# Rescheduling of the layer-norm preparation and weight quantization inside the attention pipeline, with x loads one batch earlier, a relocated idle PSUM ring slot and one more peeled batch

A Trainium2 kernel in raw Bass, reviewed for correctness before it was run.

## The reference

~~~python
import numpy as np
import jax
import jax.numpy as jnp
def _softmax(x, axis=-1):
    return jax.nn.softmax(x, axis=axis)
def _gelu(x):
    return jax.nn.gelu(x, approximate=True)
def _silu(x):
    return jax.nn.silu(x)
def _sigmoid(x):
    return jax.nn.sigmoid(x)
def _layernorm(x, axis=-1, eps=1e-05):
    m = jnp.mean(x, axis=axis, keepdims=True)
    v = jnp.var(x, axis=axis, keepdims=True)
    return (x - m) / jnp.sqrt(v + eps)
def _scatter_add(tgt, idx, src, axis=0):
    return tgt.at[idx].add(src)
def _segment_sum(src, seg, n):
    return jax.ops.segment_sum(src, seg, n)
kernel_name = 'mk_seq_preln_d1_jaxref_r4_537309'
def setup_inputs(seed: int=0):
    np.random.seed(seed)
    _w = jnp.asarray
    def _L0_attn_setup():
        import jax, jax.numpy as jnp
        import numpy as np
        B, T, E, H = (2, 512, 256, 16)
        D = E // H
        key = jax.random.key(seed)
        k = jax.random.split(key, 6)
        return {'x': jax.random.normal(k[0], (B, T, E), dtype=jnp.float32), 'w_att_val': jax.random.normal(k[1], (H, D, D), dtype=jnp.float32) * (6.0 / D) ** 0.5, 'wv_w': jax.random.normal(k[2], (E, E), dtype=jnp.float32) * E ** (-0.5), 'wv_b': jnp.zeros((E,), dtype=jnp.float32), 'out_w': jax.random.normal(k[3], (E, E), dtype=jnp.float32) * E ** (-0.5), 'out_b': jnp.zeros((E,), dtype=jnp.float32)}
    _L0_attn_in = _L0_attn_setup()
    def _L0_ffn_setup():
        import jax, jax.numpy as jnp
        import numpy as np
        BLOCK = 16
        _GRID = jnp.array([0.0, 0.5, 1.0, 1.5, 2.0, 3.0, 4.0, 6.0], dtype=jnp.float32)
        _MID = jnp.array([0.25, 0.75, 1.25, 1.75, 2.5, 3.5, 5.0], dtype=jnp.float32)
        def fp4_quant_dequant(x):
            shape = x.shape
            xb = x.reshape(shape[:-1] + (shape[-1] // BLOCK, BLOCK))
            scale = jnp.max(jnp.abs(xb), axis=-1, keepdims=True) / 6.0
            scale = jnp.maximum(scale, jnp.float32(1e-12))
            xn = xb / scale
            idx = jnp.searchsorted(_MID, jnp.abs(xn))
            q = _GRID[idx] * jnp.sign(xn) * scale
            return q.reshape(shape)
        def fp4_linear(x, w):
            xq = fp4_quant_dequant(x)
            wq = fp4_quant_dequant(w)
            return jnp.einsum('bsk,nk->bsn', xq, wq)
        key = jax.random.key(seed)
        k1, k2, k3, k4 = jax.random.split(key, 4)
        H, I = (256, 704)
        x = jax.random.normal(k1, (4, 1024, H), dtype=jnp.float32)
        w_gate = jax.random.normal(k2, (I, H), dtype=jnp.float32) * 0.02
        w_up = jax.random.normal(k3, (I, H), dtype=jnp.float32) * 0.02
        w_down = jax.random.normal(k4, (H, I), dtype=jnp.float32) * 0.02
        return {'x': x, 'w_gate': w_gate, 'w_up': w_up, 'w_down': w_down}
    _L0_ffn_in = _L0_ffn_setup()
    _d = {'L0_attn_x': _L0_attn_in['x'], 'L0_attn_w_att_val': _L0_attn_in['w_att_val'], 'L0_attn_wv_w': _L0_attn_in['wv_w'], 'L0_attn_wv_b': _L0_attn_in['wv_b'], 'L0_attn_out_w': _L0_attn_in['out_w'], 'L0_attn_out_b': _L0_attn_in['out_b'], 'L0_ffn_w_gate': _L0_ffn_in['w_gate'], 'L0_ffn_w_up': _L0_ffn_in['w_up'], 'L0_ffn_w_down': _L0_ffn_in['w_down']}
    _x0 = _d['L0_attn_x']
    _d['L0_attn_x'] = jax.random.normal(jax.random.fold_in(jax.random.key(seed), 1), (16, 512, 256), dtype=_x0.dtype)
    del _x0
    return _d
def reference(L0_attn_x, L0_attn_w_att_val, L0_attn_wv_w, L0_attn_wv_b, L0_attn_out_w, L0_attn_out_b, L0_ffn_w_gate, L0_ffn_w_up, L0_ffn_w_down):
    def _L0_attn_ref(x, w_att_val, wv_w, wv_b, out_w, out_b):
        import jax, jax.numpy as jnp
        import numpy as np
        B, T, E, H = (2, 512, 256, 16)
        D = E // H
        b, t, e = x.shape
        h, d, _ = w_att_val.shape
        x_h = x.reshape(b, t, h, d).transpose(0, 2, 1, 3)
        xw = jnp.einsum('bhtd,hde->bhte', x_h, w_att_val)
        att = jnp.einsum('bhte,bhse->bhts', xw, x_h) / jnp.sqrt(jnp.asarray(d, x.dtype))
        att = jax.nn.softmax(att, axis=-1)
        vx = x @ wv_w.T + wv_b
        vx = vx.reshape(b, t, h, d).transpose(0, 2, 1, 3)
        o = jnp.einsum('bhts,bhsd->bhtd', att, vx)
        o = o.transpose(0, 2, 1, 3).reshape(b, t, e)
        return o @ out_w.T + out_b
    def _L0_ffn_ref(x, w_gate, w_up, w_down):
        import jax, jax.numpy as jnp
        import numpy as np
        BLOCK = 16
        _GRID = jnp.array([0.0, 0.5, 1.0, 1.5, 2.0, 3.0, 4.0, 6.0], dtype=jnp.float32)
        _MID = jnp.array([0.25, 0.75, 1.25, 1.75, 2.5, 3.5, 5.0], dtype=jnp.float32)
        def fp4_quant_dequant(x):
            shape = x.shape
            xb = x.reshape(shape[:-1] + (shape[-1] // BLOCK, BLOCK))
            scale = jnp.max(jnp.abs(xb), axis=-1, keepdims=True) / 6.0
            scale = jnp.maximum(scale, jnp.float32(1e-12))
            xn = xb / scale
            idx = jnp.searchsorted(_MID, jnp.abs(xn))
            q = _GRID[idx] * jnp.sign(xn) * scale
            return q.reshape(shape)
        def fp4_linear(x, w):
            xq = fp4_quant_dequant(x)
            wq = fp4_quant_dequant(w)
            return jnp.einsum('bsk,nk->bsn', xq, wq)
        gate = fp4_linear(x, w_gate)
        y = fp4_linear(x, w_up)
        h = jax.nn.silu(gate) * y
        return fp4_linear(h, w_down)
    x = L0_attn_x
    x = x + _L0_attn_ref(_layernorm(x, axis=-1), L0_attn_w_att_val, L0_attn_wv_w, L0_attn_wv_b, L0_attn_out_w, L0_attn_out_b)
    x = x + _L0_ffn_ref(_layernorm(x, axis=-1), L0_ffn_w_gate, L0_ffn_w_up, L0_ffn_w_down)
    return x
_drawn_inputs = setup_inputs
def setup_inputs(seed=0):
    import zlib
    import numpy as np
    out = dict(_drawn_inputs(seed))
    spreads = {'L0_attn_wv_b': (0.0, 0.1), 'L0_attn_out_b': (0.0, 0.1)}
    factors = {}
    for name, (base, spread) in spreads.items():
        noise = np.random.default_rng([zlib.crc32(name.encode()), seed]).standard_normal(out[name].shape)
        drawn = base * np.exp(spread * noise) if base else spread * noise
        out[name] = jnp.asarray(drawn.astype(out[name].dtype))
    for name, factor in factors.items():
        out[name] = (out[name] * factor).astype(out[name].dtype)
    return out
~~~

## The kernel before

This version passed the check below.

Parts that the change does not touch are left out, as marked.

~~~python
import concourse.bass as bass
from concourse import mybir
from contextlib import ExitStack
F32 = mybir.dt.float32
F32R = mybir.dt.float32r
ALU = mybir.AluOpType
ACT = mybir.ActivationFunctionType
AX = mybir.AxisListType
P = 128
B, T, E = 16, 512, 256
H, D = 16, 16
I = 704
TT = T // P
TILES = B * TT
HALVES = E // P
HH = H // HALVES
QUAD = 4
QUADS = H // QUAD
PAIRS = 2
ROWS = 2
BLK = 16
VW = 32
KM = 4 * D
STORES = (4 + 2) * 16
SLABS = 2 * I // P * HALVES + HALVES * ((I + P - 1) // P)
UNIT = 3
UNITS = B - 2
FK = [(k * P, min(P, I - k * P)) for k in range((I + P - 1) // P)]
CH = I // 2
SHIFT_MIN = 2.0 ** 22 + 2
TIE_DOWN = 1.0 - 2.0 ** -22
SCALE_MIN = 1e-12
EPS = 1e-5
# ... lines 34 to 44 left out
def rounds(eng, body, first, loop, last, unroll=2):
    for n in range(first, unroll * loop[0]):
        body(n, n % 2)
    with eng.Fori(*loop) as b:
        for u in range(unroll):
            body(unroll * b + u, u % 2)
    for n in range(unroll * loop[1], last):
        body(n, n % 2)
def build(nc, x, w_att, wv_w, wv_b, out_w, out_b, w_gate, w_up, w_down, out):
    def dram(name, shape, dt):
        return nc.dram_tensor(name, shape, dt, kind="Internal").ap()
    x_rows = dram("x_rows", [B, HALVES, 4, D, HH, T], F32)
    q_rows = dram("q_rows", [B, HALVES, 2, D, HH, T], F32)
    max_rows = dram("max_rows", [B * QUADS, 2 * QUAD * TT, TT, 32], F32)
    slabs = dram("slabs", [UNITS * UNIT + 4, P, P], F32)
    slabs_kept = dram("slabs_kept", [UNITS * UNIT, P, P], F32)
    whole = ExitStack()
    with whole:
        def sb(name, shape, dt=F32, ctx=whole):
            return ctx.enter_context(nc.sbuf_tensor(name, shape, dt))
        x_all = sb("x_all", [P, TILES, E])
        ident = sb("ident", [P, P])
        xn = sb("xn", [P, TT, E])
        splits = sb("splits", [P, 4, HALVES, T], F32R)
        out_T = sb("out_T", [P, HALVES, E])
        out_bias = sb("out_bias", [P, E])
        minus_half = sb("minus_half", [P, TT])
# ... lines 72 to 76 left out
        sems = {n: whole.enter_context(nc.semaphore(n)) for n in
                ("bn_done", "mv_done", "rstd_base", "rstd_done", "xn_done", "xh_done", "qh_done",
                 "stored0", "stored1", *(f"stack_loaded{g}" for g in range(QUADS)))}
        with ExitStack() as prep:
            tiles = dict(
                qw_cols=sb("qw_cols", [P, HALVES, P], F32, prep),
# ... lines 83 to 104 left out
def load_stacks(sp, b, g, x_stack, q_stack, x_rows, q_rows, stored, stack_loaded):
    a, h0 = g * QUAD // HH, g * QUAD % HH
    sp.wait_ge(stored[a], STORES * (b + 1))
    for m in range(ROWS):
        h = h0 + PAIRS * m
        src = x_rows[bass.ds(b, 1), a, :, :, h:h + PAIRS, :]
        sp.dma_start(row_tile(x_stack[g], m).bitcast(F32),
                     src.rearrange("o k d h t -> (o k d) h t")).then_inc(stack_loaded[g], 16)
        src = q_rows[bass.ds(b, 1), a, :, :, h:h + PAIRS, :]
        for k in range(2):
            sp.dma_start(row_tile(q_stack[g], m)[2 * D * k:2 * D * k + 2 * D, :, :].bitcast(F32),
                         src.rearrange("o k d h t -> (o k d) h t")).then_inc(stack_loaded[g], 16)
def first_block(nc, ctx, x, w_att, wv_w, wv_b, out_w, out_b,
                xn, splits, v_dense, stats, mean_var, rstd, minus_half, eps, ident, x_all, out_T, out_bias,
                x_rows, q_rows, sems, qw_cols, vw_T, v_bias, q_stack, x_stack):
    def sb(name, shape, dt=F32):
        return ctx.enter_context(nc.sbuf_tensor(name, shape, dt))
    def pb(name, shape):
        return ctx.enter_context(nc.psum_tensor(name, shape, F32))
    def sem(name):
        return ctx.enter_context(nc.semaphore(name))
# ... lines 126 to 147 left out
    TURNS = [([vw_dh[:, n, a * P:(a + 1) * P] for a in range(HALVES) for n in range(HALVES)],
# ... lines 149 to 151 left out
    with nc.Block() as block:
        @block.sync
        def _(sp):
            def load_x(at, n, loaded):
                sp.dma_start(x_all[:, at * TT:(at + n) * TT, :],
                             x[at:at + n].rearrange("b (s p) e -> p (b s) e", p=P)).then_inc(loaded, 16)
            def store(a, dst, rows):
                for k, t in enumerate(rows):
# ... lines 160 to 197 left out
        def _(act):
# ... lines 199 to 217 left out
            for a in range(HALVES):
                act.wait_ge(q_made, a + 1)
                act.activation(qh[:, a, :], q_bank[a][:, :], ACT.Copy, scale=D ** -0.5).then_inc(qh_done, 1)
            move(1)
        @block.tensor
# ... lines 223 to 249 left out
        def _(dve):
            def statistics(d):
                wait(dve, mv_done, TT * d)
                for s in range(TT):
                    dve.bn_stats(stats[:, s, :], x_all[:, d * TT + s:d * TT + s + 1, :]).then_inc(bn_done, 1)
            def aggregate(d):
                dve.wait_ge(bn_done, TT * (d + 1))
                wait(dve, xn_done, TT * d)
                for s in range(TT):
# ... lines 259 to 297 left out
def attention_block(nc, ctx, x, max_rows, w_gate, w_up, w_down, slabs, slabs_kept,
# ... lines 299 to 301 left out
    def sb(name, shape, dt=F32):
        return ctx.enter_context(nc.sbuf_tensor(name, shape, dt))
    def pb(name, shape):
        return ctx.enter_context(nc.psum_tensor(name, shape, F32))
    def sem(name):
        return ctx.enter_context(nc.semaphore(name))
# ... lines 308 to 335 left out
    STACK = ROWS * 3 * 16
# ... lines 337 to 343 left out
    misc_ready, kept_used, sum_used, recip_done = (
        sem(n) for n in ("misc_ready", "kept_used", "sum_used", "recip_done"))
    w_copied, w_loaded, w_stored = sem("w_copied"), sem("w_loaded"), sem("w_stored")
    w_peak, w_scaled, w_inverted, w_tied, w_in_units, w_magnified, w_shifted, w_unshifted, w_quantized = (
        sem(n) for n in ("w_peak", "w_scaled", "w_inverted", "w_tied", "w_in_units", "w_magnified",
                         "w_shifted", "w_unshifted", "w_quantized"))
    LAST = B * QUADS - 1
    IN_STEP = {(0, 1): ("x0", "rows3"), (0, 3): ("q0", "x1", "turn0"), (1, 1): ("weights", "rows0"), (1, 3): ("v0", "turn1"),
               (2, 1): ("q1", "rows1"), (2, 3): ("proj0",), (3, 1): ("v1",), (3, 3): ("proj1", "rows2")}
    ALL = [kind for kinds in IN_STEP.values() for kind in kinds]
    PREPARE = ("x0", "q0", "x1", "q1", "v0", "v1")
    FINISH = ("rows3", "turn0", "turn1", "proj0", "proj1")
    BY_ACT = [kind for kind in ALL if kind[0] in "xqw" or kind[:4] == "turn"]
    BY_DVE = [kind for kind in ALL if kind not in BY_ACT]
    TILES_IN_RING = []
    for g in range(QUADS):
        for j in range(TT):
            TILES_IN_RING += [("max", g, QUAD * j + k) for k in range(QUAD)]
            if j % 2 == 0:
                TILES_IN_RING.append(("pv", g, j // 2))
            else:
                TILES_IN_RING += IN_STEP[g, j]
    TILES_IN_RING += [None] * (-len(TILES_IN_RING) % len(ring))
    AT = {tile: n for n, tile in enumerate(TILES_IN_RING) if tile}
    def bank(tile):
        return ring[AT[tile] % len(ring)]
    def stands(kind, b):
        if not isinstance(b, int):
            return True
        if b < 0 or b > B:
            return False
        return {0: kind not in FINISH and kind != "weights", B - 1: kind not in PREPARE and kind != "weights",
                B: kind in FINISH}.get(b, True)
    def use(kind, b, kinds=ALL):
        order = [k for k in kinds if stands(k, b)]
        if isinstance(b, int):
            before = sum(stands(k, n) for n in range(b) for k in kinds)
        else:
            before = len(kinds) * b - sum(not stands(k, 0) for k in kinds)
        return before + order.index(kind)
    def uses_before(b, kinds):
        if isinstance(b, int):
            return sum(stands(k, n) for n in range(b) for k in kinds)
        return len(kinds) * b - sum(not stands(k, 0) for k in kinds)
    def in_ring(tile, b):
        if tile is None:
            return False
        if isinstance(tile, str):
# ... lines 392 to 405 left out
    def room(tiles, b):
        counts, sample = {}, {}
        for tile in tiles:
            n, c, probe = AT[tile], b, b if isinstance(b, int) else 2
            while True:
                n -= len(ring)
                if n < 0:
                    n, c, probe = n + len(TILES_IN_RING), c - 1, probe - 1
                if isinstance(b, int) and c < -1:
                    break
                if in_ring(TILES_IN_RING[n], c):
                    semaphore, count = emptied(TILES_IN_RING[n], c)
                    size = emptied(TILES_IN_RING[n], probe)[1]
                    if semaphore not in counts or size > sample[semaphore]:
                        counts[semaphore], sample[semaphore] = count, size
                    break
        return list(counts.items())
    def prepared(c):
        return not isinstance(c, int) or c < B
    def quantizing(b):
        return not isinstance(b, int) or b < UNITS
    STATS = [(1, 0), (1, 1), (1, 2), (2, 0)]
    AGGREGATE = (2, 1)
    WEIGHTS = {(1, 0): "peak", (1, 1): "scale", (1, 2): "invert", (2, 0): "shift", (2, 1): "unshift"}
    POOL_STEP = {(0, 0): ("maxima", "values0", "halves", "x0"), (0, 1): ("values1",), (0, 3): ("values2",),
                 (1, 0): ("maxima", "q0", "values3"), (1, 1): ("halves", "x1"),
                 (1, 2): ("tie", "units"), (2, 0): ("maxima",),
                 (2, 1): ("halves",), (2, 2): ("deviation", "quantized"), (2, 3): ("q1",), (3, 0): ("maxima", "normal0"),
                 (3, 1): ("halves", "normal1"), (3, 2): ("normal2",), (3, 3): ("normal3",)}
    ZEROED = 2
    POOL_SET = ZEROED + 3 + ROWS + 2 * QUADS
    COPIES = 14
    def head_of(place):
        return 2 * (place % ROWS) + place // ROWS
    with nc.Block() as block:
        @block.gpsimd
        def _(pool):
            def fill(n, at, value):
                wait(pool, pool_set, n)
                pool.memset(at, value).then_inc(pool_set, 1)
                return n + 1
            def set_up():
                n = 0
                for u in range(2):
# ... lines 450 to 459 left out
                return n
            def deviation(d):
                pool.wait_ge(mv_done, TT * (d + 1))
                wait(pool, xn_done, TT * d)
# ... lines 464 to 476 left out
            def ready_values(b, g, first):
# ... lines 478 to 483 left out
                at = x_all[:, bass.ds(i, 1), :].rearrange("p o e -> p (o e)")
                pool.tensor_tensor(at, at, out_bias[:, :], ALU.add).then_inc(bias_added, 1)
                pool.tensor_copy(v[g][:, :, :, 0:D], v_dense[:, :, g * QUAD * D:(g + 1) * QUAD * D]
                                 .rearrange("p s (h d) -> p s h d", d=D)).then_inc(v_spread, 1)
# ... lines 488 to 492 left out
            def split(kind, b):
# ... lines 494 to 498 left out
                pool.wait_ge(stored[a], STORES * (b + 1))
                pool.tensor_tensor(high[:, a, :], at[:, :], one[:, :].broadcast_to([P, T]), ALU.mult).then_inc(high_done, 1)
                pool.wait_ge(high_done, HALVES * (b + 1) + a + 1)
                pool.tensor_tensor(low[:, a, :], at[:, :], high[:, a, :].bitcast(F32), ALU.subtract)\
                    .then_inc(low_done, 1)
            def normalize(d, s):
                if s == 0:
                    pool.wait_ge(rstd_done, d + 1)
                    pool.wait_ge(misc_ready, use("x1", d - 2) + 1)
                else:
                    pool.wait_ge(xn_done, TT * d + s)
# ... lines 510 to 516 left out
            def weights(task, b):
                if task == "tie":
                    pool.wait_ge(w_peak, b + 1)
                    pool.tensor_tensor(w_raw[:, :], w_raw[:, :], tie_down[:, :].broadcast_to([P, UNIT * P]), ALU.mult).then_inc(w_tied, 1)
                elif task == "units":
                    pool.wait_ge(w_tied, b + 1)
# ... lines 523 to 525 left out
                else:
                    pool.wait_ge(w_unshifted, b + 1)
                    pool.tensor_tensor(blocks(w_level[:, :]), blocks(w_units[:, :]), spread(w_scale[:, :], BLK),
                                       ALU.mult).then_inc(w_quantized, 1)
            def batch(b):
                first = isinstance(b, int) and b == 0
                last = isinstance(b, int) and b == B - 1
                for g in range(QUADS):
                    for j in range(TT):
                        for task in POOL_STEP.get((g, j), ()):
                            if task == "maxima":
                                if not (last and g == 3):
                                    split_maxima(QUADS * b + g + 1, (g + 1) % QUADS, first and g == 0)
                            elif task[:6] == "values":
                                ready_values(b, int(task[6]), first)
                            elif task == "halves":
                                if not (first and g == 0):
                                    add_halves(QUADS * b + g - 1, (g - 1) % QUADS)
                            elif task in ("tie", "units", "quantized"):
                                if quantizing(b):
                                    weights(task, b)
                            elif task == "deviation":
                                if prepared(b + 2):
                                    deviation(b + 2)
                            elif task[:6] == "normal":
                                if prepared(b + 2):
                                    normalize(b + 2, int(task[6]))
                            elif prepared(b + 1):
                                split(task, b)
            pool.memset(w_turned[:, :], 0.0).then_inc(w_stored, 16)
            pool.wait_ge(pool_set, set_up())
            split_maxima(0, 0, True)
            batch(0)
            with pool.Fori(1, B - 2) as b:
                batch(b)
            batch(B - 2)
            batch(B - 1)
            add_halves(LAST, QUADS - 1)
        @block.sync
        def _(sp):
            def store(c, a, dst, name, rows):
                sp.wait_ge(x_low if name[0] == "x" else q_low, HALVES * (c - 1) + a + 1)
                for k, t in enumerate(rows):
                    sp.dma_start(dst[bass.ds(c, 1), a, k].rearrange("o d h t -> (o d h) t"),
                                 t[:, a, :].bitcast(F32)).then_inc(stored[a], 16)
            def store_half(c, a):
                store(c, a, x_rows, f"x{a}", (xh, xl, xl, xh))
                store(c, a, q_rows, f"q{a}", (qh, ql))
            def batch(b):
                last = isinstance(b, int) and b == B - 1
                for g in range(QUADS):
                    i = QUADS * b + g
                    if not last:
# ... lines 579 to 581 left out
                        load_stacks(sp, b + 1, g, x_stack, q_stack, x_rows, q_rows, stored, stack_loaded)
                        if g == 3 and quantizing(b + 1):
                            sp.wait_ge(w_quantized, b + 1)
                            load_weights(b + 1)
                        if g == 1 and stands("weights", b):
                            store_weights(b)
            def load_weights(b):
                sp.dma_start(w_raw[:, :].rearrange("p (s c) -> p s c", c=P),
                             slabs[bass.ds(UNIT * b, UNIT)].rearrange("s p c -> p s c")).then_inc(w_loaded, 16)
            def store_weights(b):
                sp.wait_ge(kept_used, use("weights", b, BY_ACT) + 1)
                sp.dma_start(slabs_kept[bass.ds(UNIT * (b - 1), UNIT)].rearrange("s p c -> p s c"),
                             w_turned[:, :].rearrange("p (s c) -> p s c", c=P)).then_inc(w_stored, 16)
            for g in range(2, QUADS):
                load_stacks(sp, 0, g, x_stack, q_stack, x_rows, q_rows, stored, stack_loaded)
            sp.wait_ge(w_copied, 16 * COPIES)
            load_weights(0)
            batch(0)
            with sp.Fori(1, B - 2) as b:
                batch(b)
            batch(B - 2)
            sp.wait_ge(sum_used, use("v1", B - 2, BY_DVE) + 1)
            gate_up_T, down_T = ffn_weights(xn, splits)
            sp.wait_ge(w_stored, 16 * (1 + UNITS))
            sp.wait_ge(w_loaded, 16 * (UNITS + 1))
            gate_up_kept = slabs_kept[0:2 * I // P * HALVES].rearrange("(r a) p c -> a p r c", a=HALVES)
            for a in range(HALVES):
                sp.dma_start(gate_up_T[:, a, :].rearrange("p (r c) -> p r c", c=P), gate_up_kept[a])\
                  .then_inc(ffn_loaded, 16)
            down_kept = slabs_kept[2 * I // P * HALVES:SLABS].rearrange("(n k) p c -> k p n c", n=HALVES)
            for k, (_, width) in enumerate(FK):
                sp.dma_start(down_T[k][0:width, :].rearrange("p (n c) -> p n c", c=P), down_kept[k, 0:width])\
                  .then_inc(ffn_loaded, 16)
            batch(B - 1)
            sp.wait_ge(ffn_loaded, 16 * (HALVES + len(FK)))
        @block.tensor
        def _(pe):
# ... lines 619 to 653 left out
            def prepare(kind, c):
# ... lines 655 to 662 left out
                else:
                    pe.wait_ge(kept_used, use("x1", c - 1, BY_ACT) + 1)
                    for half in range(2):
                        s = 2 * a + half
# ... lines 667 to 708 left out
            def quad(b, g, first, last):
# ... lines 710 to 712 left out
                for j in range(TT):
# ... lines 714 to 724 left out
                        weigh_values(b, g, False)
                    for kind in IN_STEP.get((g, j), ()):
                        if stands(kind, b):
                            other(kind, b)
            def batch(b):
                for g in range(QUADS):
                    quad(b, g, isinstance(b, int) and b == 0, isinstance(b, int) and b == B - 1)
            for g in range(2):
                for n in range(PAIRS * TT):
                    max_scores(-1, g + 2, n)
            pe.wait_ge(pool_set, POOL_SET)
            batch(0)
            with pe.Fori(1, B - 2) as b:
                batch(b)
            batch(B - 2)
            batch(B - 1)
            weigh_values(B, 0, True)
            for kind in [kind for kind in ALL if kind in FINISH]:
                other(kind, B)
        @block.scalar
        def _(act):
            def exponentials(i, j, start):
                for k in range(QUAD):
                    act.wait_ge(s_ready, QUAD * (TT * i + j) + k + 1)
                    if k == 0 and j % 2 == 0 and not start:
                        act.wait_ge(pv_done, 2 * (i - 1) + 1 + j // 2)
                    act.activation(probs[j][:, k, :], scores[k][:, :], ACT.Exp).then_inc(p_ready, 1)
# ... lines 752 to 761 left out
            def keep_weights(b):
                act.wait_ge(misc_ready, use("weights", b) + 1)
                act.wait_ge(w_stored, 16 * b)
                act.activation(w_turned[:, :], bank("weights")[:, 0:UNIT * P], ACT.Copy).then_inc(kept_used, 1)
            def weight_magnitude(b):
                act.wait_ge(w_in_units, b + 1)
                act.activation(w_level[:, :], w_units[:, :], ACT.Abs, scale=2.0 ** 22).then_inc(w_magnified, 1)
            def keep(kind, c):
                a = int(kind[1])
# ... lines 771 to 774 left out
                else:
                    wait(act, q_low, HALVES * (c - 1) + a)
                    act.activation(raw_q[:, :], bank(kind)[:, :], ACT.Copy, scale=D ** -0.5).then_inc(kept_used, 1)
            def quad(b, g, first, last):
                i = QUADS * b + g
                for j in range(TT):
                    exponentials(i, j, first and g == 0)
                    if j == 0 and not (first and g == 0):
                        end_half(i - 1, (g - 1) % QUADS)
                    if j == 2:
                        begin_half(i, g)
                    for kind in IN_STEP.get((g, j), ()):
                        if stands(kind, b) and kind[:4] == "turn":
                            turn(kind, b)
                        if stands(kind, b) and kind[0] in "xq":
                            keep(kind, b + 1)
                        if stands(kind, b) and kind == "weights":
                            keep_weights(b)
                    if (g, j) == (1, 3) and quantizing(b):
                        weight_magnitude(b)
                    if j == 0 and not (last and g == 3):
                        store_maxima(i + 1, (g + 1) % QUADS)
                    if j == 1 and not (last and g == 3):
                        load_maxima(i + 1, (g + 1) % QUADS)
            def store_maxima(i, g):
                act.wait_ge(m_turned, i + 1)
                act.dma_start(max_rows[bass.ds(i, 1)].rearrange("o c r t -> (o r) c t"), max_turned[g % 2][:, :])\
                   .then_inc(max_stored, 16)
            def load_maxima(i, g):
                act.wait_ge(max_stored, 16 * (i + 1))
                if isinstance(i, int) and i < 2:
                    act.wait_ge(pool_set, ZEROED)
                rows = max_rows[bass.ds(i, 1)].rearrange("o (l h s) r t -> (o l) h (s r t)", l=2, h=QUAD)
                for m in range(ROWS):
                    act.dma_start(max_stack[g % 2][KM * m:KM * m + 2, :, :].bitcast(F32),
                                  rows[:, PAIRS * m:PAIRS * m + PAIRS, :]).then_inc(max_loaded[g], 16)
            def load_x(c):
                act.dma_start(x_all[:, bass.ds(TT * c, TT), :],
                             x[bass.ds(c, 1)].rearrange("o (s p) e -> p (o s) e", p=P)).then_inc(x_loaded, 16)
            def batch(b):
                if prepared(b + 2):
                    load_x(b + 2)
                for g in range(QUADS):
                    quad(b, g, isinstance(b, int) and b == 0, isinstance(b, int) and b == B - 1)
            def copy_weights():
                full, rest = I // P, I % P
                tiles = 2 * I // P
                gate_up = slabs[0:HALVES * tiles].rearrange("(r a) p c -> a p r c", a=HALVES)
                down = slabs[HALVES * tiles:SLABS].rearrange("(n k) p c -> n p k c", n=HALVES)
                filler = slabs[SLABS:].rearrange("(r a) p c -> a p r c", a=HALVES)
                for a in range(HALVES):
                    cols = slice(a * P, (a + 1) * P)
                    act.dma_start(gate_up[a][:, 0:full, :], w_gate[0:full * P, cols].rearrange("(r p) c -> p r c", p=P))\
                       .then_inc(w_copied, 16)
                    act.dma_start(gate_up[a][:, full + 1:tiles, :],
                                  w_up[P - rest:I, cols].rearrange("(r p) c -> p r c", p=P)).then_inc(w_copied, 16)
                act.dma_start(slabs[HALVES * full:HALVES * full + HALVES, 0:rest].rearrange("a p c -> p a c"),
                              w_gate[full * P:I, :].rearrange("p (a c) -> p a c", c=P)).then_inc(w_copied, 16)
                act.dma_start(slabs[HALVES * full:HALVES * full + HALVES, rest:P].rearrange("a p c -> p a c"),
                              w_up[0:P - rest, :].rearrange("p (a c) -> p a c", c=P)).then_inc(w_copied, 16)
                for n in range(HALVES):
                    act.dma_start(down[n][:, 0:full, :],
                                  w_down[n * P:(n + 1) * P, 0:full * P].rearrange("p (k c) -> p k c", c=P))\
                       .then_inc(w_copied, 16)
                last = down[:, :, full, :].rearrange("n p c -> p n c")
                part = w_down[:, full * P:I].rearrange("(n p) c -> p n c", p=P)
                act.dma_start(last[:, :, 0:rest], part).then_inc(w_copied, 16)
                act.dma_start(last[:, :, rest:P], part[:, :, 0:P - rest]).then_inc(w_copied, 16)
                for at, src, n in ((0, w_gate, full), (full, w_up, 1)):
                    for a in range(HALVES):
                        act.dma_start(filler[a][:, at:at + n],
                                      src[0:n * P, a * P:(a + 1) * P].rearrange("(r p) c -> p r c", p=P))                           .then_inc(w_copied, 16)
            copy_weights()
            store_maxima(0, 0)
            load_maxima(0, 0)
            batch(0)
            with act.Fori(1, B - 2) as b:
                batch(b)
            batch(B - 2)
            batch(B - 1)
            end_half(LAST, QUADS - 1)
            turn("turn0", B)
            turn("turn1", B)
        @block.vector
        def _(dve):
            def reduce_max(i, g, k):
                n, m = divmod(k, ROWS)
                p, s = divmod(n, TT)
                at = TT * (PAIRS * m + p) + s
                tile = bank(("max", (g - 2) % QUADS, k))
                dve.wait_ge(m_ready, QUAD * TT * i + k + 1)
                dve.tensor_reduce(neg_max[g % 2][:, at:at + 1], tile[:, :],
                                  AX.X, ALU.max, negate=True).then_inc(m_used, 1)
            def turn_maxima(i, g, start):
# ... lines 869 to 871 left out
                dve.transpose(max_turned[g % 2][:, :], max_cols[g % 2][:, :]).then_inc(m_turned, 1)
            def statistics(d, tiles):
                wait(dve, mv_done, TT * d)
                dve.wait_ge(x_loaded, 16 * (d - 1))
                for s in tiles:
                    dve.bn_stats(stats[:, s, :], x_all[:, bass.ds(d * TT + s, 1), :]).then_inc(bn_done, 1)
            def aggregate_waits(d):
                dve.wait_ge(bn_done, TT * (d + 1))
                wait(dve, xn_done, TT * d)
            def aggregate():
                for s in range(TT):
                    dve.bn_aggr(mean_var[:, s, :], stats[:, s, :]).then_inc(mv_done, 1)
            def weights(task, b):
                if task == "peak":
                    dve.wait_ge(w_loaded, 16 * (b + 1))
                    dve.tensor_reduce(w_scale[:, :], blocks(w_raw[:, :]), AX.X, ALU.max, apply_absolute_value=True)\
                       .then_inc(w_peak, 1)
# ... lines 889 to 930 left out
            def quad(b, g, first, last):
                i = QUADS * b + g
                ahead = not (last and g >= 2)
                turning = not (last and g == 3)
                norm = prepared(b + 2)
                for j in range(TT):
                    for s in range(TT):
                        if s == 2 and norm and (g, j) == AGGREGATE:
                            aggregate_waits(b + 2)
                        if ahead:
                            reduce_max(i + 2, (g + 2) % QUADS, TT * j + s)
                        if s == 2 and quantizing(b) and (g, j) in WEIGHTS:
                            weights(WEIGHTS[g, j], b)
                        if j == 0 and s == 3 and turning:
                            turn_maxima(i + 1, (g + 1) % QUADS, first and g == 0)
                        if s == 2 and norm and (g, j) == AGGREGATE:
                            aggregate()
                    for kind in IN_STEP.get((g, j), ()):
                        if stands(kind, b):
                            other(kind, b)
                    if norm and (g, j) in STATS:
                        statistics(b + 2, (STATS.index((g, j)),))
            def batch(b):
                for g in range(QUADS):
                    quad(b, g, isinstance(b, int) and b == 0, isinstance(b, int) and b == B - 1)
            for g in range(2):
                for k in range(QUAD * TT):
                    reduce_max(g, g, k)
                if g == 0:
                    turn_maxima(g, g, True)
            batch(0)
            with dve.Fori(1, B - 2) as b:
                batch(b)
            batch(B - 2)
            batch(B - 1)
            for kind in ("rows3", "proj0", "proj1"):
                other(kind, B)
def ffn_block(nc, ctx, x_all, ident, minus_half, eps, gate_up_T, down_T, out):
    def sb(name, shape, dt=F32):
        return ctx.enter_context(nc.sbuf_tensor(name, shape, dt))
    def pb(name, shape):
        return ctx.enter_context(nc.psum_tensor(name, shape, F32))
    def sem(name):
        return ctx.enter_context(nc.semaphore(name))
    def pair(name, shape, dt=F32):
        return [sb(f"{name}{u}", shape, dt) for u in range(2)]
# ... lines 977 to 980 left out
    gate = pair("gate", [P, 2, CH])
    h, hq, h_T = pair("h", [P, I]), pair("hq", [P, I]), pair("h_T", [P, len(FK), P])
    h_units, h_mag, h_level = pair("h_units", [P, I]), pair("h_mag", [P, I]), pair("h_level", [P, I])
    h_scale, h_inverse = pair("h_scale", [P, I // BLK]), pair("h_inverse", [P, I // BLK])
# ... lines 985 to 995 left out
    MOVES = 3
    S = 6
    ROUNDS = (-4, (1, TILES // 4 - 1), TILES + 2, 4)
    def exists(n):
        return not isinstance(n, int) or 0 <= n < TILES
    with nc.Block() as block:
        @block.gpsimd
        def _(pool):
            def deviation(n, u):
                pool.wait_ge(f_mv, n + 1)
                wait(pool, f_xn, n - 1)
# ... lines 1007 to 1009 left out
                pool.tensor_tensor(rstd[u][:, :], rstd[u][:, :], minus_half[:, 0:1], ALU.pow)\
                    .then_inc(f_rstd, 1)
            def scale_back(n, level, scale, out, step, freed, freed_by, done):
                pool.wait_ge(step, S * (n + 1))
                wait(pool, freed, freed_by)
                pool.tensor_tensor(blocks(out), blocks(level), spread(scale, BLK), ALU.mult).then_inc(done, 1)
            def body(n, u):
                if exists(n + 4):
# ... lines 1018 to 1026 left out
        def _(dve):
            def amax(n, src, scale, step, freed):
                wait(dve, freed, n - 1)
                dve.tensor_reduce(scale, blocks(src), AX.X, ALU.max, apply_absolute_value=True)\
                   .then_inc(step, 1)
            def scale_of(n, scale, step):
                dve.wait_ge(step, S * n + 1)
                dve.tensor_scalar(scale, scale, 1.0 / 6.0, SCALE_MIN, ALU.mult, ALU.max).then_inc(step, 1)
            def invert(n, scale, inverse, step):
                dve.wait_ge(step, S * n + 2)
                dve.reciprocal(inverse, scale).then_inc(step, 1)
            def in_units(n, src, inverse, units, step):
                dve.wait_ge(step, S * n + 3)
                dve.scalar_tensor_tensor(out=blocks(units), in0=blocks(src), scalar=TIE_DOWN,
                                         in1=spread(inverse, BLK), op0=ALU.mult, op1=ALU.mult)\
                   .then_inc(step, 1)
            def shift(n, mag, units, level, step, mag_done):
                dve.wait_ge(mag_done, n + 1)
                dve.scalar_tensor_tensor(out=level, in0=mag, scalar=SHIFT_MIN, in1=units,
                                         op0=ALU.max, op1=ALU.subtract).then_inc(step, 1)
            def unshift(n, mag, level, step):
                dve.wait_ge(step, S * n + 5)
                dve.scalar_tensor_tensor(out=level, in0=mag, scalar=SHIFT_MIN, in1=level,
                                         op0=ALU.max, op1=ALU.subtract).then_inc(step, 1)
            def body(n, u):
# ... lines 1052 to 1089 left out
                if exists(n - 2):
                    dve.wait_ge(y_made, n - 1)
                    at = x_all[:, bass.ds(n - 2, 1), :].rearrange("p o e -> p (o e)")
                    dve.tensor_tensor(at, y_bank[:, :], at, ALU.add).then_inc(y_added, 1)
                if has_h:
                    shift(n, hs[3], hs[2], hs[4], h_step, h_mag_done)
# ... lines 1096 to 1109 left out
        def _(act):
            def magnitude(n, units, mag, step, done):
                act.wait_ge(step, S * n + 4)
                act.activation(mag, units, ACT.Abs, scale=2.0 ** 22).then_inc(done, 1)
            def body(n, u):
                if exists(n - 1):
# ... lines 1116 to 1191 left out
_INS = ['L0_attn_x', 'L0_attn_w_att_val', 'L0_attn_wv_w', 'L0_attn_wv_b', 'L0_attn_out_w', 'L0_attn_out_b',
        'L0_ffn_w_gate', 'L0_ffn_w_up', 'L0_ffn_w_down']
_OUTS = [((16, 512, 256), 'float32')]
def kernel(**inputs):
# ... lines 1196 to 1201 left out
    for name in _INS:
        a = _np.ascontiguousarray(inputs[name])
        arrays[f"in_{name}_dram"] = a
        args.append(nc.dram_tensor(f"in_{name}_dram", a.shape, _mybir.dt.from_np(a.dtype), kind="ExternalInput").ap())
    for i, (shape, dtype) in enumerate(_OUTS):
        dt = _mybir.dt.from_np(_np.dtype(dtype))
        args.append(nc.dram_tensor(f"out_{i}_dram", shape, dt, kind="ExternalOutput").ap())
# ... lines 1209 to 1213 left out
~~~

## The change

The change moves the statistics, aggregation and normalization of batch b+2 earlier within batch b, and shifts the weight quantization chain later, to spread Vector, Pool and Scalar work more evenly. The x load for a batch is now issued one batch sooner, gated on the statistics of the batch before it. Batch B-3 is peeled from every engine's loop so that no load runs past the last batch or the last weight unit, which lets `slabs` shrink to exactly `UNITS * UNIT`. The single idle slot of the PSUM ring moves from the end of the tile list to just after the `(0, 2)` step.

~~~diff
--- before.py
+++ after.py
@@ -55,9 +55,9 @@
         return nc.dram_tensor(name, shape, dt, kind="Internal").ap()
     x_rows = dram("x_rows", [B, HALVES, 4, D, HH, T], F32)
     q_rows = dram("q_rows", [B, HALVES, 2, D, HH, T], F32)
     max_rows = dram("max_rows", [B * QUADS, 2 * QUAD * TT, TT, 32], F32)
-    slabs = dram("slabs", [UNITS * UNIT + 4, P, P], F32)
+    slabs = dram("slabs", [UNITS * UNIT, P, P], F32)
     slabs_kept = dram("slabs_kept", [UNITS * UNIT, P, P], F32)
     whole = ExitStack()
     with whole:
         def sb(name, shape, dt=F32, ctx=whole):
@@ -354,17 +354,20 @@
     PREPARE = ("x0", "q0", "x1", "q1", "v0", "v1")
     FINISH = ("rows3", "turn0", "turn1", "proj0", "proj1")
     BY_ACT = [kind for kind in ALL if kind[0] in "xqw" or kind[:4] == "turn"]
     BY_DVE = [kind for kind in ALL if kind not in BY_ACT]
+    IDLE_AFTER = (0, 2)
     TILES_IN_RING = []
     for g in range(QUADS):
         for j in range(TT):
             TILES_IN_RING += [("max", g, QUAD * j + k) for k in range(QUAD)]
             if j % 2 == 0:
                 TILES_IN_RING.append(("pv", g, j // 2))
+                if (g, j) == IDLE_AFTER:
+                    TILES_IN_RING.append(None)
             else:
                 TILES_IN_RING += IN_STEP[g, j]
-    TILES_IN_RING += [None] * (-len(TILES_IN_RING) % len(ring))
+    assert len(TILES_IN_RING) % len(ring) == 0
     AT = {tile: n for n, tile in enumerate(TILES_IN_RING) if tile}
     def bank(tile):
         return ring[AT[tile] % len(ring)]
     def stands(kind, b):
@@ -423,19 +426,18 @@
     def prepared(c):
         return not isinstance(c, int) or c < B
     def quantizing(b):
         return not isinstance(b, int) or b < UNITS
-    STATS = [(1, 0), (1, 1), (1, 2), (2, 0)]
-    AGGREGATE = (2, 1)
-    WEIGHTS = {(1, 0): "peak", (1, 1): "scale", (1, 2): "invert", (2, 0): "shift", (2, 1): "unshift"}
-    POOL_STEP = {(0, 0): ("maxima", "values0", "halves", "x0"), (0, 1): ("values1",), (0, 3): ("values2",),
-                 (1, 0): ("maxima", "q0", "values3"), (1, 1): ("halves", "x1"),
-                 (1, 2): ("tie", "units"), (2, 0): ("maxima",),
-                 (2, 1): ("halves",), (2, 2): ("deviation", "quantized"), (2, 3): ("q1",), (3, 0): ("maxima", "normal0"),
-                 (3, 1): ("halves", "normal1"), (3, 2): ("normal2",), (3, 3): ("normal3",)}
+    STATS = {(0, 2): (0, 1), (0, 3): (2, 3)}
+    AGGREGATE = (1, 2)
+    WEIGHTS = {(1, 3): "peak", (2, 0): "scale", (2, 1): "invert", (3, 0): "shift", (3, 1): "unshift"}
+    POOL_STEP = {(0, 0): ("maxima", "values0", "halves", "x0"), (0, 1): ("values1",), (0, 3): ("values2", "values3"),
+                 (1, 0): ("maxima", "q0"), (1, 1): ("halves", "x1"), (1, 3): ("deviation",), (2, 0): ("maxima", "normal0"),
+                 (2, 1): ("halves", "normal1"), (2, 2): ("tie", "units"), (2, 3): ("q1", "normal2"),
+                 (3, 0): ("maxima",), (3, 1): ("halves", "normal3"), (3, 2): ("quantized",)}
     ZEROED = 2
     POOL_SET = ZEROED + 3 + ROWS + 2 * QUADS
-    COPIES = 14
+    COPIES = 12
     def head_of(place):
         return 2 * (place % ROWS) + place // ROWS
     with nc.Block() as block:
         @block.gpsimd
@@ -555,10 +557,11 @@
             pool.memset(w_turned[:, :], 0.0).then_inc(w_stored, 16)
             pool.wait_ge(pool_set, set_up())
             split_maxima(0, 0, True)
             batch(0)
-            with pool.Fori(1, B - 2) as b:
+            with pool.Fori(1, B - 3) as b:
                 batch(b)
+            batch(B - 3)
             batch(B - 2)
             batch(B - 1)
             add_halves(LAST, QUADS - 1)
         @block.sync
@@ -596,15 +599,16 @@
                 load_stacks(sp, 0, g, x_stack, q_stack, x_rows, q_rows, stored, stack_loaded)
             sp.wait_ge(w_copied, 16 * COPIES)
             load_weights(0)
             batch(0)
-            with sp.Fori(1, B - 2) as b:
+            with sp.Fori(1, B - 3) as b:
                 batch(b)
+            batch(B - 3)
             batch(B - 2)
             sp.wait_ge(sum_used, use("v1", B - 2, BY_DVE) + 1)
             gate_up_T, down_T = ffn_weights(xn, splits)
             sp.wait_ge(w_stored, 16 * (1 + UNITS))
-            sp.wait_ge(w_loaded, 16 * (UNITS + 1))
+            sp.wait_ge(w_loaded, 16 * UNITS)
             gate_up_kept = slabs_kept[0:2 * I // P * HALVES].rearrange("(r a) p c -> a p r c", a=HALVES)
             for a in range(HALVES):
                 sp.dma_start(gate_up_T[:, a, :].rearrange("p (r c) -> p r c", c=P), gate_up_kept[a])\
                   .then_inc(ffn_loaded, 16)
@@ -733,10 +737,11 @@
                 for n in range(PAIRS * TT):
                     max_scores(-1, g + 2, n)
             pe.wait_ge(pool_set, POOL_SET)
             batch(0)
-            with pe.Fori(1, B - 2) as b:
+            with pe.Fori(1, B - 3) as b:
                 batch(b)
+            batch(B - 3)
             batch(B - 2)
             batch(B - 1)
             weigh_values(B, 0, True)
             for kind in [kind for kind in ALL if kind in FINISH]:
@@ -789,10 +794,13 @@
                         if stands(kind, b) and kind[0] in "xq":
                             keep(kind, b + 1)
                         if stands(kind, b) and kind == "weights":
                             keep_weights(b)
-                    if (g, j) == (1, 3) and quantizing(b):
+                    if (g, j) == (2, 3) and quantizing(b):
                         weight_magnitude(b)
+                    if (g, j) == (1, 0) and prepared(b + 3):
+                        act.wait_ge(bn_done, TT * (b + 3))
+                        load_x(b + 3)
                     if j == 0 and not (last and g == 3):
                         store_maxima(i + 1, (g + 1) % QUADS)
                     if j == 1 and not (last and g == 3):
                         load_maxima(i + 1, (g + 1) % QUADS)
@@ -811,10 +819,8 @@
             def load_x(c):
                 act.dma_start(x_all[:, bass.ds(TT * c, TT), :],
                              x[bass.ds(c, 1)].rearrange("o (s p) e -> p (o s) e", p=P)).then_inc(x_loaded, 16)
             def batch(b):
-                if prepared(b + 2):
-                    load_x(b + 2)
                 for g in range(QUADS):
                     quad(b, g, isinstance(b, int) and b == 0, isinstance(b, int) and b == B - 1)
             def copy_weights():
                 full, rest = I // P, I % P
@@ -839,18 +845,20 @@
                 last = down[:, :, full, :].rearrange("n p c -> p n c")
                 part = w_down[:, full * P:I].rearrange("(n p) c -> p n c", p=P)
                 act.dma_start(last[:, :, 0:rest], part).then_inc(w_copied, 16)
                 act.dma_start(last[:, :, rest:P], part[:, :, 0:P - rest]).then_inc(w_copied, 16)
-                for at, src, n in ((0, w_gate, full), (full, w_up, 1)):
-                    for a in range(HALVES):
-                        act.dma_start(filler[a][:, at:at + n],
-                                      src[0:n * P, a * P:(a + 1) * P].rearrange("(r p) c -> p r c", p=P))                           .then_inc(w_copied, 16)
+                for a in range(HALVES):
+                    n = (UNITS * UNIT - SLABS) // HALVES
+                    act.dma_start(filler[a], w_gate[0:n * P, a * P:(a + 1) * P].rearrange("(r p) c -> p r c", p=P))\
+                       .then_inc(w_copied, 16)
+            load_x(2)
             copy_weights()
             store_maxima(0, 0)
             load_maxima(0, 0)
             batch(0)
-            with act.Fori(1, B - 2) as b:
+            with act.Fori(1, B - 3) as b:
                 batch(b)
+            batch(B - 3)
             batch(B - 2)
             batch(B - 1)
             end_half(LAST, QUADS - 1)
             turn("turn0", B)
@@ -948,9 +956,9 @@
                     for kind in IN_STEP.get((g, j), ()):
                         if stands(kind, b):
                             other(kind, b)
                     if norm and (g, j) in STATS:
-                        statistics(b + 2, (STATS.index((g, j)),))
+                        statistics(b + 2, STATS[g, j])
             def batch(b):
                 for g in range(QUADS):
                     quad(b, g, isinstance(b, int) and b == 0, isinstance(b, int) and b == B - 1)
             for g in range(2):
@@ -958,10 +966,11 @@
                     reduce_max(g, g, k)
                 if g == 0:
                     turn_maxima(g, g, True)
             batch(0)
-            with dve.Fori(1, B - 2) as b:
+            with dve.Fori(1, B - 3) as b:
                 batch(b)
+            batch(B - 3)
             batch(B - 2)
             batch(B - 1)
             for kind in ("rows3", "proj0", "proj1"):
                 other(kind, B)
~~~

## The check

The check is the build for the chip, then a run in the instruction-level simulator with its race detector on. The run must end, and the outputs must be finite and agree with the reference within bounds. The ways it can end:

A. it passes
B. a data race: two accesses to the same memory (SBUF, PSUM or DRAM) that nothing orders, a PSUM bank conflict among them
C. a semaphore race: a wait that different increments can meet, or an increment or clear that is not ordered with a wait and can change what the wait sees
D. deadlock or hang: instructions wait on each other for ever, whether the build finds the cycle, the simulator stops, or the run times out
E. NaN or inf turns up in an output or on the way
F. wrong values: finite, but they differ from the reference by more than the check allows
G. a read of memory that was never written or still holds another tile's data, or an access out of bounds
H. the build refuses the kernel: no space, an operand or instruction that the hardware rules do not allow, or a check of the builder such as low-precision accumulation
I. the chip stops the program with an error

## The review, before the run

**Weight slabs.** `SLABS` is 22 + 12 = 34 and `UNITS * UNIT` is 42. The filler `slabs[SLABS:]` is 8 slabs, 4 per half; `n` is 4, so both sides of each filler DMA are [128, 4, 128]. The copies are 4 + 2 + 2 + 2 + 2 = 12, matching `COPIES = 12`. The symbolic loop is now b = 1..12, so `load_weights(b + 1)` reaches unit 13, slabs 39 to 41. Batch 13 is an int and `quantizing(14)` is false. That makes 14 loads, matching `16 * UNITS`. Safe.

**x loads.** `load_x(2)` is issued up front, and `load_x(b + 3)` for b = 0..12 covers 3..15, 14 in all. `statistics(15)` waits for 16 * 14. The gate `bn_done >= TT * (b + 3)` is met by `statistics(b + 2)`, which itself waited for the previous load. So at most one x load is in flight and no wait can be met by another's partial increments. Each batch has its own slice of `x_all`, so nothing is overwritten.

**Possible cycle at that gate.** Scalar at (1, 0) waits for Vector's (0, 3). Vector there needs the max tiles that PE writes in (0, 3), and x data issued a batch earlier. PE's tiles in (0, 3) need only Scalar's work up to (0, 2), such as `begin_half`. No cycle.

**stats, mean_var, rstd, xn.** `stats` is rewritten only after `mv_done >= TT * d`. `aggregate_waits` at (1, 2) waits for `xn_done >= TT * d`, met by `normal3` at Pool (3, 1) of the previous batch. `deviation` at (1, 3) waits on `mv_done` and `xn_done`. `normalize` overwrites `xn` only after `misc_ready` passes `use("x1", d - 2) + 1`, which PE reaches in (0, 3). These waits carry counts, not positions, so the earlier places remain ordered.

**Weight chain.** The order is peak (1, 3), scale (2, 0), invert (2, 1), Pool tie and units (2, 2), Scalar magnitude (2, 3), shift (3, 0), unshift (3, 1), quantized (3, 2). It is largely the old chain one quad later. `w_level` is overwritten at (2, 3), after `keep_weights` at (1, 1) waited for PE's transpose. `w_raw` is reloaded only after `w_quantized`. SP's wait in g == 3 is for Pool (3, 2), which needs nothing that SP issues later.

**Pool steps.** Every task in the old `POOL_STEP` appears once in the new one. `values3` at (0, 3) needs the last value product of the previous batch's quad 3, which PE issues in (0, 0). Spreads keep their order.

**PSUM ring.** There are 64 max tiles, 8 pv and 15 others: 87, plus one `None` = 88. Four score banks leave four of the eight PSUM banks, so the assert holds; the ring's definition is not shown. At the wrap, positions 0..3 follow max 14, max 15, `proj1` and `rows2`. In trip b = 1, `proj1` of batch 0 never existed, so its symbolic count is weak (`sum_used >= 4`). The real previous occupant is ("max", 3, 12) at position 82, covered by the `m_used` waits of positions 0 and 1. At (0, 3), k14 now waits for pv(0, 1), and k15 skips the `None` to k9.

**Tail.** At batch B, `rows3` and `proj0`/`proj1` share bank 2, `turn0` follows `rows2` in bank 3 and `turn1` follows pv(3, 1) in bank 1. `turn0` at 23 walks back past ("pv", 0, 1) at batch B, a lookup the old layout did not reach there. It is safe if `in_ring` rejects that tile, as it evidently already does for other pv tiles of that batch.

**Loops.** All five engines use `Fori(1, B - 3)` and then run B-3, B-2 and B-1. The int and symbolic forms of `use` agree at 13. No arithmetic changes.

Least trusted: the ring after the slot moved, with `in_ring` and `emptied` hidden.

A 0.84, B 0.05, C 0.02, D 0.05, E 0.005, F 0.01, G 0.01, H 0.01, I 0.005

Forecast: A

## The result

The version passed the check. It also gave the right result on a Trainium2 chip.

## An earlier try

An earlier version of this change failed with a semaphore race:

~~~text
SemaphoreRace: DVE (I-5180) waits for semaphore $138 x_loaded >= 16, which can be met by Activation (I-3783) (incremented it to 16) and also by Activation (I-3804) (incremented it to 32): on hardware the wait may pass after either.
~~~

From that version to this one:

~~~diff
--- before.py
+++ after.py
@@ -50,19 +50,19 @@
             body(unroll * b + u, u % 2)
     for n in range(unroll * loop[1], last):
         body(n, n % 2)
 def build(nc, x, w_att, wv_w, wv_b, out_w, out_b, w_gate, w_up, w_down, out):
     def dram(name, shape, dt):
         return nc.dram_tensor(name, shape, dt, kind="Internal").ap()
     x_rows = dram("x_rows", [B, HALVES, 4, D, HH, T], F32)
     q_rows = dram("q_rows", [B, HALVES, 2, D, HH, T], F32)
     max_rows = dram("max_rows", [B * QUADS, 2 * QUAD * TT, TT, 32], F32)
-    slabs = dram("slabs", [UNITS * UNIT + 4, P, P], F32)
+    slabs = dram("slabs", [UNITS * UNIT, P, P], F32)
     slabs_kept = dram("slabs_kept", [UNITS * UNIT, P, P], F32)
     whole = ExitStack()
     with whole:
         def sb(name, shape, dt=F32, ctx=whole):
             return ctx.enter_context(nc.sbuf_tensor(name, shape, dt))
         x_all = sb("x_all", [P, TILES, E])
         ident = sb("ident", [P, P])
         xn = sb("xn", [P, TT, E])
         splits = sb("splits", [P, 4, HALVES, T], F32R)
@@ -430,19 +430,19 @@
     STATS = {(0, 2): (0, 1), (0, 3): (2, 3)}
     AGGREGATE = (1, 2)
     WEIGHTS = {(1, 3): "peak", (2, 0): "scale", (2, 1): "invert", (3, 0): "shift", (3, 1): "unshift"}
     POOL_STEP = {(0, 0): ("maxima", "values0", "halves", "x0"), (0, 1): ("values1",), (0, 3): ("values2", "values3"),
                  (1, 0): ("maxima", "q0"), (1, 1): ("halves", "x1"), (1, 3): ("deviation",), (2, 0): ("maxima", "normal0"),
                  (2, 1): ("halves", "normal1"), (2, 2): ("tie", "units"), (2, 3): ("q1", "normal2"),
                  (3, 0): ("maxima",), (3, 1): ("halves", "normal3"), (3, 2): ("quantized",)}
     ZEROED = 2
     POOL_SET = ZEROED + 3 + ROWS + 2 * QUADS
-    COPIES = 14
+    COPIES = 12
     def head_of(place):
         return 2 * (place % ROWS) + place // ROWS
     with nc.Block() as block:
         @block.gpsimd
         def _(pool):
             def fill(n, at, value):
                 wait(pool, pool_set, n)
                 pool.memset(at, value).then_inc(pool_set, 1)
                 return n + 1
@@ -601,19 +601,19 @@
             load_weights(0)
             batch(0)
             with sp.Fori(1, B - 3) as b:
                 batch(b)
             batch(B - 3)
             batch(B - 2)
             sp.wait_ge(sum_used, use("v1", B - 2, BY_DVE) + 1)
             gate_up_T, down_T = ffn_weights(xn, splits)
             sp.wait_ge(w_stored, 16 * (1 + UNITS))
-            sp.wait_ge(w_loaded, 16 * (UNITS + 1))
+            sp.wait_ge(w_loaded, 16 * UNITS)
             gate_up_kept = slabs_kept[0:2 * I // P * HALVES].rearrange("(r a) p c -> a p r c", a=HALVES)
             for a in range(HALVES):
                 sp.dma_start(gate_up_T[:, a, :].rearrange("p (r c) -> p r c", c=P), gate_up_kept[a])\
                   .then_inc(ffn_loaded, 16)
             down_kept = slabs_kept[2 * I // P * HALVES:SLABS].rearrange("(n k) p c -> k p n c", n=HALVES)
             for k, (_, width) in enumerate(FK):
                 sp.dma_start(down_T[k][0:width, :].rearrange("p (n c) -> p n c", c=P), down_kept[k, 0:width])\
                   .then_inc(ffn_loaded, 16)
             batch(B - 1)
@@ -791,18 +791,21 @@
                     for kind in IN_STEP.get((g, j), ()):
                         if stands(kind, b) and kind[:4] == "turn":
                             turn(kind, b)
                         if stands(kind, b) and kind[0] in "xq":
                             keep(kind, b + 1)
                         if stands(kind, b) and kind == "weights":
                             keep_weights(b)
                     if (g, j) == (2, 3) and quantizing(b):
                         weight_magnitude(b)
+                    if (g, j) == (1, 0) and prepared(b + 3):
+                        act.wait_ge(bn_done, TT * (b + 3))
+                        load_x(b + 3)
                     if j == 0 and not (last and g == 3):
                         store_maxima(i + 1, (g + 1) % QUADS)
                     if j == 1 and not (last and g == 3):
                         load_maxima(i + 1, (g + 1) % QUADS)
             def store_maxima(i, g):
                 act.wait_ge(m_turned, i + 1)
                 act.dma_start(max_rows[bass.ds(i, 1)].rearrange("o c r t -> (o r) c t"), max_turned[g % 2][:, :])\
                    .then_inc(max_stored, 16)
             def load_maxima(i, g):
@@ -811,20 +814,18 @@
                     act.wait_ge(pool_set, ZEROED)
                 rows = max_rows[bass.ds(i, 1)].rearrange("o (l h s) r t -> (o l) h (s r t)", l=2, h=QUAD)
                 for m in range(ROWS):
                     act.dma_start(max_stack[g % 2][KM * m:KM * m + 2, :, :].bitcast(F32),
                                   rows[:, PAIRS * m:PAIRS * m + PAIRS, :]).then_inc(max_loaded[g], 16)
             def load_x(c):
                 act.dma_start(x_all[:, bass.ds(TT * c, TT), :],
                              x[bass.ds(c, 1)].rearrange("o (s p) e -> p (o s) e", p=P)).then_inc(x_loaded, 16)
             def batch(b):
-                if prepared(b + 3):
-                    load_x(b + 3)
                 for g in range(QUADS):
                     quad(b, g, isinstance(b, int) and b == 0, isinstance(b, int) and b == B - 1)
             def copy_weights():
                 full, rest = I // P, I % P
                 tiles = 2 * I // P
                 gate_up = slabs[0:HALVES * tiles].rearrange("(r a) p c -> a p r c", a=HALVES)
                 down = slabs[HALVES * tiles:SLABS].rearrange("(n k) p c -> n p k c", n=HALVES)
                 filler = slabs[SLABS:].rearrange("(r a) p c -> a p r c", a=HALVES)
                 for a in range(HALVES):
@@ -839,22 +840,22 @@
                               w_up[0:P - rest, :].rearrange("p (a c) -> p a c", c=P)).then_inc(w_copied, 16)
                 for n in range(HALVES):
                     act.dma_start(down[n][:, 0:full, :],
                                   w_down[n * P:(n + 1) * P, 0:full * P].rearrange("p (k c) -> p k c", c=P))\
                        .then_inc(w_copied, 16)
                 last = down[:, :, full, :].rearrange("n p c -> p n c")
                 part = w_down[:, full * P:I].rearrange("(n p) c -> p n c", p=P)
                 act.dma_start(last[:, :, 0:rest], part).then_inc(w_copied, 16)
                 act.dma_start(last[:, :, rest:P], part[:, :, 0:P - rest]).then_inc(w_copied, 16)
-                for at, src, n in ((0, w_gate, full), (full, w_up, 1)):
-                    for a in range(HALVES):
-                        act.dma_start(filler[a][:, at:at + n],
-                                      src[0:n * P, a * P:(a + 1) * P].rearrange("(r p) c -> p r c", p=P))                           .then_inc(w_copied, 16)
+                for a in range(HALVES):
+                    n = (UNITS * UNIT - SLABS) // HALVES
+                    act.dma_start(filler[a], w_gate[0:n * P, a * P:(a + 1) * P].rearrange("(r p) c -> p r c", p=P))\
+                       .then_inc(w_copied, 16)
             load_x(2)
             copy_weights()
             store_maxima(0, 0)
             load_maxima(0, 0)
             batch(0)
             with act.Fori(1, B - 3) as b:
                 batch(b)
             batch(B - 3)
             batch(B - 2)
~~~

## Which parts matter

Each of these was run through the same check:

- the change without its part at lines 559 to 606 (from `with pool.Fori(1, B - 2) as b:`) of the kernel before: was refused by the build ("IndexError: For AP AP { tensor: Py(0x7f9305b0fec0), offset: Int(0), ap: BoxedI64Pairs([[16384, 42], [128, 128], [1, 128]]), const_val: None, runtime_checks: RuntimeChecks(None), dep_tracking_offset: None }, index DynSlice(start=RuntimeValue(val=BinaryOp(left=RuntimeValue(val=BinaryOp(left=RuntimeValue(val=RegisterHandles(handles=(RegisterHandle(name="SP_SP___fori_802_i_snap_805", engine=SP),)), min_val=1, max_val=13, guaranteed_mod_val=0, out_of_modulus=1), right=RuntimeValue(val=1, min_val=1, max_val=1, guaranteed_mod_val=0, out_of_modulus=1), op=add), ")
- the change without its part at lines 737 to 795 (from `with pe.Fori(1, B - 2) as b:`) of the kernel before: deadlocked ("DeadlockException: Deadlock detected! / simulate(): machine quiescent with 38 timeline(s) still parked — deadlock: /   core 0 I-1502: parked on DeviceAcquire { device: Engine { engine: PE, component: WAIT_STAGE }, role: OTHER, parts: DeviceParts { mask: 65535, mode: 0 } }")
- the change without its part at lines 815 to 846 (from `if prepared(b + 2):`) of the kernel before: was refused by the build ("IndexError: slice (Some(0), Some(5), None) for dimension 1 is out of range [0, 4] for [128, 4, 128] /   line 94, in build: attention_block(nc, ctx, x, max_rows, w_gate, w_up, w_down, slabs, slabs_kept, **tiles) /   line 749, in attention_block: @block.scalar")

## Why

**x loads.** This is the riskiest place, and the earlier try decides it. There, `load_x(b + 3)` stood ungated at the start of `batch`, so the load for batch 3 could be issued with no wait on `load_x(2)` between them. The detector reported that the Vector wait `x_loaded >= 16` could be met by increments to 16 and to 32.

The final version issues the load at Scalar's `(1, 0)`, behind `act.wait_ge(bn_done, TT * (b + 3))`. `statistics(b + 2)` brings `bn_done` to exactly `TT * (b + 3)`, and it first waited on `dve.wait_ge(x_loaded, 16 * (d - 1))` with d = b + 2. The previous load has therefore landed and its wait has passed before the next load is issued. A gate of `TT * (b + 2)` would already be met by the previous batch's statistics, so it would not by itself prove that the load for batch b + 2 has landed (by count; not run).

**Where the gate stands.** `STATS` now places the last `bn_stats` at Vector's `(0, 3)`, and Scalar's gate comes after its `(1, 0)` exponentials. In code order Scalar has then served all of quad 0, so Vector's `(0, 3)` can be reached. The passing run shows no cycle. The same wait at the start of `batch` would stand before the quad 0 exponentials and risk a cycle (not run).

**The Scalar and PE part.** Without it the run deadlocked. Two things were then wrong. Only `load_x(2)` was ever issued, so `statistics(3)`, first reached in trip b = 1, could never see 32. Earlier in code order, in batch 0, `weight_magnitude` stood at Scalar's `(1, 3)` and waited for `w_in_units`, while Pool's "units" had moved to `(2, 2)`. The message names only a parked PE instruction, so it does not say which stopped the run.

**Weight slabs.** `UNITS * UNIT` is 42. With `Fori(1, B - 3)` the symbolic b ends at 12, so `load_weights(b + 1)` ends at unit 13, slabs 39 to 41. At the peeled batch 13, `quantizing(14)` is false. With the old Pool and SP part the build refused the index: its message prints an extent of 42 and a loop value with `max_val=13`, which gives unit 14, from slab 42 on.

The loads are then 14, matching `sp.wait_ge(w_loaded, 16 * UNITS)`. The earlier try already had SP's `Fori(1, B - 3)` but still waited for `16 * (UNITS + 1)`. By the same count that wait could never be met; the race stopped the run first, so this is not run.

**Filler.** `SLABS` is 34, leaving 8 slabs, 4 per half, and `n = (UNITS * UNIT - SLABS) // HALVES` is 4. The old filler wrote `0:5` and the build refused it against `[0, 4]`. The copies now number 4 + 2 + 2 + 2 + 2 = 12, as `COPIES` says.

**Norm buffers.** `aggregate_waits` holds `mean_var` until `xn_done >= TT * d`, and `normalize` holds `xn` until `misc_ready` passes `use("x1", d - 2) + 1`. These waits name counts, so moving the steps kept the order.

**PSUM ring.** 64 max tiles, 8 pv, 15 others and one `None` make 88, and the assert holds. `IDLE_AFTER` must name an even j: with an odd one no `None` is added, the list is 87 long, and the assert fails for any ring longer than one bank whose length divides 88, as this one's does, since 87 and 88 share no factor (not run).

**Not settled.** No run isolates the ring's new idle place, the peel of PE alone, of Scalar alone or of Vector alone, or each moved Pool step.

## On a chip

The version also gave the right result on a Trainium2 chip, so what stays open includes timing that differs between runs. The Trainium skill's page "DMA: Bandwidth & Descriptors" says that when two DMAs in flight share a semaphore, a wait can pass on the later one's early completions; that this version keeps one x load open at a time rests on the code's `bn_done` gate.

## The review in hindsight

The forecast was right. The deciding step was on the x loads: "So at most one x load is in flight and no wait can be met by another's partial increments." It was reached by matching `TT * (b + 3)` to `statistics(b + 2)`, and it is exactly the point on which the earlier try failed. The counts of 12 copies, 14 weight loads and 4 filler slabs per half were also worked out, and two of the left-out runs agree with the last two.

One step was thin. On the weight chain the review said "It is largely the old chain one quad later" and listed the places, but did not trace Scalar's moved wait for a cycle as it did for the x gate. In step order Scalar's `(2, 3)` comes after Pool's `(2, 2)`, which comes after Vector's `(2, 1)`; tracing that neither needs anything Scalar does after its `(2, 3)` would have closed it. Likewise "These waits carry counts, not positions, so the earlier places remain ordered" rules out early passage but not a deadlock. The run without the Scalar and PE part did deadlock, though it does not separate the moved magnitude from the missing x load.

## What to carry to other kernels

When a load is moved a trip earlier, check that its semaphore cannot have two loads open at once. Gate the new load on a count that proves the earlier load's wait has passed, and compute that count.

When a buffer shrinks because a loop's last trip is peeled, recount every index, fill and final wait tied to the old trip count. When a wait or its producer moves on one engine, look up the place of the other and check that both still stand in a workable order.
